# A change to a kernel

A Trainium2 kernel in raw Bass. Each change is traced through the code before it is run; then its result is given, and at the end why.

## The inputs

The reference program's inputs, by name, type and shape:

~~~text
x: float32 [4, 256, 256]
ctx_512: float32 [4, 256, 64]
g_xattn: float32 [1]
g_ffn: float32 [1]
L0_xattn_W0: float32 [8, 64, 32]
L0_xattn_a_self0: float32 [8, 32]
L0_xattn_a_neigh0: float32 [8, 32]
L0_xattn_b0: float32 [8, 32]
L0_xattn_W1: float32 [8, 256, 32]
L0_xattn_a_self1: float32 [8, 32]
L0_xattn_a_neigh1: float32 [8, 32]
L0_xattn_b1: float32 [8, 32]
L0_ffn_router_w: float32 [16, 256]
L0_ffn_router_bias: float32 [16]
L0_ffn_Wu: float32 [16, 256, 128]
L0_ffn_Wg: float32 [16, 256, 128]
L0_ffn_Wd: float32 [16, 128, 256]
L0_ffn_Su: float32 [1, 256, 256]
L0_ffn_Sg: float32 [1, 256, 256]
L0_ffn_Sd: float32 [1, 256, 256]
~~~

## The kernel

This version passes the check below. Parts that the changes do not touch are left out, as marked.

~~~python
from contextlib import ExitStack
import concourse.bass as bass
from concourse import mybir
F32 = mybir.dt.float32
F32R = mybir.dt.float32r
U32 = mybir.dt.uint32
ALU = mybir.AluOpType
ACT = mybir.ActivationFunctionType
AX = mybir.AxisListType
P = 128
HEADS, F_OUT = 8, 32
# ... lines 12 to 22 stand in the diff
LO_ROW = 32
UNITS = ((0, 0), (1, 0), (2, 0), (0, 1), (3, 0), (1, 1), (2, 1), (3, 1))
MASK_SLOT = {-1: 0, 0: 1, 1: 2, 2: 3}
SLOT = {u: k for k, u in enumerate(UNITS)}
GROUPS = 4
def flamingo_block(nc, x, ctx_t, gates, w0, w1, a_self, a_neigh, b0, b1, router_t, router_bias,
                   wu, wg, su, sg, wd, sd, out):
    B, N, D = x.shape
    T = N // P
    C = D // P
    HF = HEADS * F_OUT
    HO = F_OUT + 1
    F_IN = ctx_t.shape[1]
    LAYERS = 2
    NU = len(UNITS)
    x_view = x.rearrange("g (t p) d -> g p t d", p=P)
    out_view = out.rearrange("g (t p) d -> g p t d", p=P)
    with ExitStack() as ctx:
        def sb(name, shape, dt=F32):
            return ctx.enter_context(nc.sbuf_tensor(name, shape, dt))
        def psum(name, shape):
            return ctx.enter_context(nc.psum_tensor(name, shape, F32))
# ... lines 45 to 59 stand in the diff
        a_bc = [[sb(f"a{i}_{n}", [P, HF]) for n in ("self", "neigh")] for i in range(LAYERS)]
        gate_raw = sb("gate_raw", [P, 2])
        gate = sb("gate", [P, 2])
        rt_raw = sb("rt_raw", [P, C, EXPERTS])
# ... lines 64 to 77 left out
        x_max = sb("x_max", [P, B, T])
        x_less = sb("x_less", [P, T, D])
# ... lines 80 to 97 stand in the diff
        z_pos = sb("z_pos", [P, T, HF])
        att = sb("att", [P, T, HF])
        h1_t = sb("h1_t", [P, 2, C, N])
# ... lines 101 to 103 left out
        x_hi = sb("x_hi", [P, B, C, N], F32R)
        x_lo = sb("x_lo", [P, B, C, N], F32R)
# ... lines 106 to 115 left out
        comb_rows = sb("comb_rows", [64, B, N], F32R)
        y_out = x_hat
# ... lines 118 to 129 stand in the diff
        gat_landed = [sem(f"gat{i}_landed") for i in range(LAYERS)]
        router_landed = sem("router_landed")
        up_landed = [sem(f"up_landed{i}") for i in range(STEPS // LOT)]
        down_landed = sem("down_landed")
        out_stored = sem("out_stored")
        pool_const, const_ready = sem("pool_const"), sem("const_ready")
        gate_ready, sel_ready, rt_ready = sem("gate_ready"), sem("sel_ready"), sem("rt_ready")
        gat_ready, masks_ready = sem("gat_ready"), sem("masks_ready")
        up_hi_ready, up_ready = sem("up_hi_ready"), sem("up_ready")
        dve_step, pool_step = sem("dve_step"), sem("pool_step")
# ... lines 140 to 150 stand in the diff
        xhat_ready, xhat_turned = sem("xhat_ready"), sem("xhat_turned")
        hi_ready, lo_ready = sem("hi_ready"), sem("lo_ready")
        logits_ready, rexp_in, rexp_out = sem("logits_ready"), sem("rexp_in"), sem("rexp_out")
        comb_ready, comb_turned, comb_rows_ready = (sem("comb_ready"), sem("comb_turned"),
                                                    sem("comb_rows_ready"))
        dve_ffn = sem("dve_ffn")
        up_done, comb_spread, tanh_done = sem("up_done"), sem("comb_spread"), sem("tanh_done")
        ug_read, hid_ready, down_done, y_ready = (sem("ug_read"), sem("hid_ready"),
                                                  sem("down_done"), sem("y_ready"))
# ... lines 160 to 162 left out
        def graph_after(k, layer):
            a, i = unit(k)
            return a if i == layer else None
        @block.sync
        def _(sp):
            def load_graph(a):
                sp.dma_start(x_res[:, a], x_view[a]).then_inc(x_landed[a], 16)
                sp.dma_start(xc_t[0:F_IN, a, :], ctx_t[a]).then_inc(ctx_landed[a], 16)
            load_graph(0)
            sp.dma_start(w_raw[0][0:F_IN], w0.rearrange("(c p) n -> p c n", p=F_IN)).then_inc(gat_landed[0], 16)
            sp.dma_start(a_bc[0][0][:], a_self[0].partition_broadcast(P)).then_inc(gat_landed[0], 16)
            sp.dma_start(a_bc[0][1][:], a_neigh[0].partition_broadcast(P)).then_inc(gat_landed[0], 16)
            sp.dma_start(w_raw[0][F_IN:F_IN + 1, 0, :], b0.partition_broadcast(1)).then_inc(gat_landed[0], 16)
            load_graph(1)
            sp.dma_start(gate_raw[:], gates.partition_broadcast(P)).then_inc(gates_landed, 16)
            load_graph(2)
# ... lines 179 to 185 stand in the diff
            for n, first in enumerate(range(0, STEPS, LOT)):
                if first >= RAW_SLOTS:
                    sp.wait_ge(up_ready, first - RAW_SLOTS + LOT)
                for k, (routed, shared) in enumerate(((wu, su), (wg, sg))):
# ... lines 190 to 202 left out
            sp.wait_ge(out_stored, 16 * B)
        @block.gpsimd
        def _(pool):
            steps = [0]
            def link(ins):
                ins.then_inc(pool_step, 1)
                steps[0] += 1
                pool.wait_ge(pool_step, steps[0])
            pool.memset(ident[:], 0.0).then_inc(pool_const, 1)
# ... lines 212 to 228 stand in the diff
                if a:
                    pool.wait_ge(mask_ready, a)
                for t in range(T):
                    pool.tensor_scalar(x_less[:, t], x_res[:, a, t], x_max[:, a, t:t + 1], None, ALU.subtract)
# ... lines 233 to 236 left out
            def less_gate(a):
                if a == 0:
                    pool.wait_ge(gate_ready, 1)
                for t in range(T):
# ... lines 241 to 252 stand in the diff
            def split(e):
                pool.wait_ge(up_landed[e // LOT], 32 if (e // LOT + 1) * LOT <= EXPERTS else 64)
                raw = up_raw[:, e % RAW_SLOTS]
                pool.tensor_copy(up_hi[:, e], raw).then_inc(up_hi_ready, 1)
                pool.wait_ge(up_hi_ready, e + 1)
                pool.tensor_tensor(up_lo[:, e], raw, up_hi[:, e].bitcast(F32),
                                   ALU.subtract).then_inc(up_ready, 1)
            splits = iter(range(STEPS))
            for k in range(-1, NU + 1):
                if k in MASK_SLOT:
                    mask_scale(MASK_SLOT[k])
                if k + 1 < NU:
# ... lines 265 to 270 stand in the diff
                                                base=-off, pattern=[[-1, EXPERTS], [0, P]],
                                                channel_multiplier=1))
                    pool.tensor_copy(sel[:], sel_f).then_inc(sel_ready, 1)
                if graph_after(k - 1, 1) is not None:
                    norm_rstd(graph_after(k - 1, 1))
                if k >= 0:
                    for _ in range(3):
                        e = next(splits, None)
                        if e is not None:
                            split(e)
        @block.scalar
        def _(act):
# ... lines 283 to 315 stand in the diff
                    act.wait_ge(elu_sum, k)
                act.activation(z_exp[:], z[:], ACT.Exp)
                act.activation(z_pos[:], z[:], ACT.Relu).then_inc(elu_act, 1)
            def evict_h1(a):
# ... lines 320 to 326 stand in the diff
                if a:
                    act.wait_ge(mask_turned, a)
                for t in range(T):
                    last = act.activation(mask[:, t], x_less[:, t], ACT.Exp, scale=m_scale[:, a, t:t + 1])
# ... lines 331 to 365 stand in the diff
                if n >= 2:
                    act.wait_ge(ug_read, n - 1)
                act.activation(th[:, e % 2], ps_ug[e % UG_BANKS][:, 0, :], ACT.Tanh, scale=0.5
# ... lines 369 to 380 left out
        def _(dve):
            marks = [0, 0]
            def mark(ins):
                ins.then_inc(dve_step, 1)
                marks[0] += 1
            def settle():
                dve.wait_ge(dve_step, marks[0])
            def link(ins):
# ... lines 389 to 408 stand in the diff
                    K = F_IN
                mark(dve.memset(w_rows[i][:], 0.0))
                dve.wait_ge(gat_landed[i], 64)
                prod = w_prod[0:K, 0:c, :]
                for side, (a, factor) in enumerate(((a_bc[i][0], 1.0 - SLOPE), (a_bc[i][1], 1.0))):
# ... lines 414 to 417 left out
                    for cc in range(c):
                        to = w_rows[i][0:K, cc, side, :].rearrange("p (g q) -> p g q", g=GROUPS)[:, :, 0:8]
                        of = w_score[0:K, cc, :].rearrange("p (v g) -> p g v", v=2)
                        last = dve.tensor_scalar(to.rearrange("p g (v r) -> p g v r", v=2),
# ... lines 422 to 428 left out
            def moments(src, of_var, ready):
# ... lines 430 to 435 left out
                dve.tensor_scalar(of_var, meanvar[:, :, 1], EPS, None, ALU.add).then_inc(ready, 1)
            def mask_stats(a):
                dve.wait_ge(x_landed[a], 16)
                dve.tensor_reduce(x_max[:, a], x_res[:, a], AX.X, ALU.max).then_inc(x_max_ready, 1)
                moments(x_res[:, a], m_var[:, a], m_var_ready)
            def row_biases(k):
                dve.wait_ge(rows_ready, k + 1)
                if k == 0:
                    dve.wait_ge(masks_ready, 1)
# ... lines 445 to 473 stand in the diff
                dve.tensor_tensor(z[:].rearrange("p t (h o) -> p t h o", h=HEADS), pv[:, :, :, 0:F_OUT],
                                  inv_sum[:].unsqueeze(3).to_broadcast([P, T, HEADS, F_OUT]), ALU.mult
                                  ).then_inc(z_done, 1)
            def add_elu(k):
                a, i = UNITS[k]
                dve.wait_ge(elu_act, k + 1)
                turned = sum(1 for b, l in UNITS[:k] if l == 0)
                if turned:
                    dve.wait_ge(z_turned, turned)
                dve.scalar_tensor_tensor(att[:], z_exp[:], 1.0, z_pos[:], ALU.min, ALU.add).then_inc(elu_sum, 1)
                if i == 1:
                    dve.wait_ge(elu_sum, k + 1)
                    dve.wait_ge(xg_ready, a + 1)
                    dve.scalar_tensor_tensor(x_res[:, a], att[:], gate[:, 0:1], x_res[:, a],
                                             ALU.mult, ALU.add).then_inc(x2_ready, 1)
            def norm_stats(a):
                dve.wait_ge(x2_ready, a + 1)
                moments(x_res[:, a], n_var[:, a], n_var_ready)
            def hat(a):
# ... lines 493 to 495 left out
                for t in range(T):
                    last = dve.tensor_scalar(x_hat[:, t], x_res[:, a, t], meanvar[:, t, 0:1],
                                             n_rstd[:, a, t:t + 1], ALU.subtract, ALU.mult)
# ... lines 499 to 505 stand in the diff
                dve.wait_ge(router_landed, 32)
                link(dve.tensor_copy(rt_hi[:], rt_raw[:]))
                dve.tensor_tensor(rt_lo[:], rt_raw[:], rt_hi[:].bitcast(F32), ALU.subtract).then_inc(rt_ready, 1)
            def top_two_in(a):
                logits = ps_mix[:, 0:T * EXPERTS].rearrange("p (t e) -> p t e", t=T)
                dve.wait_ge(logits_ready, a + 1)
                mark(dve.tensor_reduce(logit_max[:], logits, AX.X, ALU.max))
                link(dve.tensor_tensor(biased[:], logits, rbias[:].unsqueeze(1).to_broadcast([P, T, EXPERTS]),
                                       ALU.add))
                dve.tensor_tensor(r_exp[:], logits, logit_max[:].unsqueeze(2).to_broadcast([P, T, EXPERTS]),
                                  ALU.subtract).then_inc(rexp_in, 1)
            def top_two(a):
                for t in range(T):
                    mark(dve.max(top8[:, t], biased[:, t]))
                settle()
                for t in range(T):
                    mark(dve.max_index(top_at[:, t], top8[:, t], biased[:, t]))
                settle()
                link(dve.tensor_copy(top_at_f[:], top_at[:]))
            def weigh(a):
# ... lines 526 to 538 left out
                dve.scalar_tensor_tensor(combine[:], picked[:], 0.5,
                                         r_inv[:].unsqueeze(2).to_broadcast([P, T, EXPERTS]),
                                         ALU.mult, ALU.mult).then_inc(comb_ready, 1)
            def combine_rows(a):
                dve.wait_ge(comb_turned, a + 1)
                rows = ps_mix[0:EXPERTS, 0:N]
                link(dve.tensor_copy(comb_rows[0:EXPERTS, a], rows))
                dve.tensor_tensor(comb_rows[LO_ROW:LO_ROW + EXPERTS, a], rows,
                                  comb_rows[0:EXPERTS, a].bitcast(F32), ALU.subtract
                                  ).then_inc(comb_rows_ready, 1)
# ... lines 549 to 576 stand in the diff
                dve.wait_ge(tanh_done, n + 1)
                dve.scalar_tensor_tensor(hid[:, e % 2], th[:, e % 2], 1.0, u, ALU.add, ALU.mult
# ... lines 579 to 583 left out
                if e < EXPERTS:
                    dve.tensor_tensor(hid[:, e % 2], hid[:, e % 2], gt, ALU.mult).then_inc(ug_read, 1)
# ... lines 586 to 592 left out
            def final(g):
                dve.wait_ge(down_done, STEPS * (g + 1))
                if g:
                    dve.wait_ge(out_stored, 16 * g)
# ... lines 597 to 606 stand in the diff
                for h in range(HEADS):
                    edge(k, h)
                    task(k, h)
            for g in range(B):
                for e in range(STEPS):
                    step(g, e)
                    if g == 0 and e < 2 * HEADS:
                        task(NU + e // HEADS, e % HEADS)
# ... lines 615 to 625 stand in the diff
                        last = pe.transpose(ps_mix[:, c * N + t * P:c * N + (t + 1) * P],
                                            src[:, t, c * P:(c + 1) * P], ident[:])
# ... lines 628 to 634 stand in the diff
                pe.wait_ge(gat_ready, i + 1)
                if i == 0:
                    pe.wait_ge(ctx_landed[a], 16)
# ... lines 638 to 644 stand in the diff
                        src = xc_t[:, a, :] if i == 0 else h1_t[:, a % 2, c, :]
                        last = pe.matmul(ps_rows[:, side], w_rows[i][:, c, side, :], src,
                                         start=(c == 0), stop=(c == chunks - 1))
                last.then_inc(rows_ready, 1)
# ... lines 649 to 707 stand in the diff
                    for j, (c, l, r) in enumerate(todo):
                        last = pe.matmul(ps_mix[:, t * EXPERTS:(t + 1) * EXPERTS], l[:, a, c, t * P:(t + 1) * P],
                                         r[:, c, :], start=(j == 0), stop=(j == len(todo) - 1))
# ... lines 711 to 717 stand in the diff
            def task(k, h):
                before, after = k - 1, k + 1
                gone, routed = graph_after(before, 1), graph_after(before - 1, 1)
# ... lines 721 to 738 stand in the diff
                    pe.wait_ge(up_ready, e + 1)
                if e == 0:
                    pe.wait_ge(lo_ready, g + 1)
                if n >= UG_BANKS:
                    pe.wait_ge(ug_read, n - UG_BANKS + 1)
                for k in range(2):
                    parts = [(up_hi, x_hi), (up_hi, x_lo), (up_lo, x_hi)]
                    todo = [(c, w, m) for c in range(C) for w, m in parts]
                    for j, (c, w, m) in enumerate(todo):
                        last = pe.matmul(ps_ug[e % UG_BANKS][:, k, :], w[:, e, k, c * P:(c + 1) * P],
                                         m[:, g, c, :], start=(j == 0), stop=(j == len(todo) - 1))
                last.then_inc(up_done, 1)
            def spread_combine(g, e):
# ... lines 752 to 757 left out
                for k in range(2):
                    last = pe.matmul(ps_comb[:, k, :], sel[:, e + k, :], comb_rows[:, g], start=True, stop=True)
                last.then_inc(comb_spread, 1)
            def down(g, e):
# ... lines 762 to 766 left out
                if e == 0:
                    if g:
# ... lines 769 to 793 stand in the diff
                        spread_combine(g, e)
# ... lines 795 to 842 left out
~~~

## The check

Each version is built for the chip and then run in the instruction-level simulator with its race detector on. The run must end, and the outputs must be finite and agree with the reference within bounds. A version can fail by a data race, a semaphore race, a deadlock, NaN or inf, wrong values, a read of memory that it has not written, or a refusal by the build. The simulator fills memory that was never written with NaN and refuses most reads of bytes that still belong to an earlier tile. The race detector takes semaphore waits and drains, with what follows from them, as order. Queue order serves between TensorE's matmuls and transposes, except in the row-tile case below; on another engine it does not order a compute instruction's write after an earlier compute instruction's read, whatever the distance. It also counts as data races, when nothing orders them, two engines on one PSUM bank and 32-partition quadrant, reads included; two matmuls from different row tiles of one tiling mode into one bank and quadrant; and two Pool instructions in which different Q7 cores both read or both write the same 16 partitions, the cores being counted from each operand's start partition. A wait on an engine's compute instruction covers its earlier compute instructions. Most reads of SBUF or PSUM bytes last written under another tensor's name are refused, padding included.

## Change 1, to the kernel above

~~~diff
--- before.py
+++ after.py
@@ -12,11 +12,12 @@
 SLOPE = 0.2
 MASK_SCALE = 1.0e10
 EPS = 1.0e-5
-HALF_ROOM = 38.0
+ROOM = 36.0
 OFF = 1.0e30
 EXPERTS, SHARED = 16, 2
 STEPS = EXPERTS + SHARED
 UG_BANKS = 3
+PAIRS = HEADS // 2
 LAG = 2
 LOT = 3
 RAW_SLOTS = 3
@@ -45,15 +46,20 @@
         def sem(name):
             return ctx.enter_context(nc.semaphore(name))
         ident = sb("ident", [P, P])
-        ones = sb("ones", [1, P])
-        pick = sb("pick", [P, HEADS])
+        pick = sb("pick", [P, 3, HEADS])
         sel = sb("sel", [64, EXPERTS, P], F32R)
         expert_id = sb("expert_id", [P, EXPERTS])
         minus_half = sb("minus_half", [P, T])
+        sel_row = sb("sel_row", [P, HEADS, P], F32R)
         r_mask = sb("r_mask", [P, 2])
-        b_mask = sb("b_mask", [P, 4])
+        kind = sb("kind", [P, 3])
+        of_head = sb("of_head", [P, HEADS])
+        t_scale = sb("t_scale", [P, 1])
+        t_room = sb("t_room", [P, 1])
+        of_s = sb("of_s", [P, 1])
+        of_top = sb("of_top", [P, 1])
         w_raw = [sb("w0_raw", [F_IN + 1, 1, HF]), sb("w1_raw", [P, C, HF])]
-        b1_row = sb("b1_row", [1, HF])
+        b1_bc = sb("b1_bc", [P, HF])
         w_rows = [sb("w0_rows", [F_IN + 1, 1, 2, P]), sb("w1_rows", [P, C, 2, P])]
         w_score = sb("w_score", [P, C, HEADS])
         w_prod = sb("w_prod", [P, C, HF])
@@ -80,18 +86,21 @@
         mask = sb("mask", [P, T, D])
         mask_t = sb("mask_t", [P, B, C, N])
         row_max = sb("row_max", [P, 2])
-        over = sb("over", [P, 1])
-        room = sb("room", [P, 1])
-        d_bias = sb("d_bias", [P, 1])
+        both = sb("both", [P, 1])
+        top = sb("top", [P, 1])
+        top_of = sb("top_of", [P, 1])
+        t_bias = sb("t_bias", [P, 1])
         r_bias = sb("r_bias", [P, 2])
-        b_bias = sb("b_bias", [P, 4])
-        rows_e = sb("rows_e", [P, 3, N])
-        rows_h = sb("rows_h", [P, 3, N], F32R)
-        rows_rb = sb("rows_rb", [P, 3, N], F32R)
-        rows_d = sb("rows_d", [P, N])
-        d_nat = sb("d_nat", [P, 2, C, HEADS])
+        rows_e = sb("rows_e", [P, N])
+        rows_h = sb("rows_h", [P, N], F32R)
+        rows_r = sb("rows_r", [P, 2, N], F32R)
+        rows_t = sb("rows_t", [P, N])
+        rows_q = sb("rows_q", [P, N])
+        t_nat = sb("t_nat", [P, 2, C, 3, HEADS])
+        feat_raw = sb("feat_raw", [P, C, HF])
         feat = sb("feat", [P, 2, C, HEADS, HO])
         prob = sb("prob", [P, 4, C, N])
+        pv_t = sb("pv_t", [P, PAIRS, N])
         inv_sum = sb("inv_sum", [P, T, HEADS])
         z = sb("z", [P, T, HF])
         z_exp = sb("z_exp", [P, T, HF])
@@ -118,12 +127,15 @@
         ffn_room = mask_t[:].rearrange("p a c n -> p (a c) n")
         hid, th, hid_out = ffn_room[:, 0:2], ffn_room[:, 2:4], ffn_room[:, 4:7]
         sel_f = down_w[0:64, 0:EXPERTS // 2].rearrange("p a (e q) -> p (a e) q", q=P)
-        ps_edge = [psum(f"ps_edge{i}", [P, 2, N]) for i in range(3)]
+        ps_edge = [psum(f"ps_edge{i}", [P, 2, N]) for i in range(2)]
         ps_rows = psum("ps_rows", [P, 2, N])
         ps_feat = psum("ps_feat", [P, C, HF])
-        ps_pv = psum("ps_pv", [P, T, 512])
-        ps_mix = psum("ps_mix", [P, 512])
-        ps_ug, ps_comb, ps_acc = ps_edge, ps_rows, ps_feat
+        ps_pv = psum("ps_pv", [P, PAIRS, N])
+        ps_nat = psum("ps_nat", [P, T, 512])
+        ps_mix = ps_nat[:, 0, :]
+        ps_ug = ps_edge + [ps_feat]
+        ps_comb = ps_rows
+        ps_acc = ps_pv[:, 0:T, :]
         x_landed = [sem(f"x{a}_landed") for a in range(B)]
         ctx_landed = [sem(f"ctx{a}_landed") for a in range(B)]
         gates_landed = sem("gates_landed")
@@ -140,11 +152,14 @@
         m_var_ready, x_max_ready, m_scale_ready = sem("m_var_ready"), sem("x_max_ready"), sem("m_scale_ready")
         mask_ready, mask_turned, mask_t_ready = sem("mask_ready"), sem("mask_turned"), sem("mask_t_ready")
         xg_ready = sem("xg_ready")
-        rows_ready, feat_ps, r_bias_ready, bias_ready = (sem("rows_ready"), sem("feat_ps"),
-                                                         sem("r_bias_ready"), sem("bias_ready"))
-        rows_exp, rb_ready, d_rows_ready = sem("rows_exp"), sem("rb_ready"), sem("d_rows_ready")
-        feat_ready, d_ps, d_ready = sem("feat_ready"), sem("d_ps"), sem("d_ready")
-        edge_ready, p_done, pv_done = sem("edge_ready"), sem("p_done"), sem("pv_done")
+        rows_ready, feat_ps, r_bias_ready, t_bias_ready = (sem("rows_ready"), sem("feat_ps"),
+                                                           sem("r_bias_ready"), sem("t_bias_ready"))
+        rows_exp, rows_r_ready, rows_t_ready = sem("rows_exp"), sem("rows_r_ready"), sem("rows_t_ready")
+        rows_q_ready, t_ps, t_nat_ready = sem("rows_q_ready"), sem("t_ps"), sem("t_nat_ready")
+        raw_ready, weight_ready, feat_ready = sem("raw_ready"), sem("weight_ready"), sem("feat_ready")
+        pv_zeroed, edge_ready, p_done, pv_done = (sem("pv_zeroed"), sem("edge_ready"), sem("p_done"),
+                                                  sem("pv_done"))
+        pv_out, pv_turned = sem("pv_out"), sem("pv_turned")
         z_done, elu_act, elu_sum, z_turned, h1_ready = (sem("z_done"), sem("elu_act"), sem("elu_sum"),
                                                         sem("z_turned"), sem("h1_ready"))
         x2_ready, n_var_ready, n_rstd_ready = sem("x2_ready"), sem("n_var_ready"), sem("n_rstd_ready")
@@ -179,7 +194,7 @@
             sp.dma_start(w_raw[1][:], w1.rearrange("(c p) n -> p c n", p=P)).then_inc(gat_landed[1], 16)
             sp.dma_start(a_bc[1][0][:], a_self[1].partition_broadcast(P)).then_inc(gat_landed[1], 16)
             sp.dma_start(a_bc[1][1][:], a_neigh[1].partition_broadcast(P)).then_inc(gat_landed[1], 16)
-            sp.dma_start(b1_row[:], b1.partition_broadcast(1)).then_inc(gat_landed[1], 16)
+            sp.dma_start(b1_bc[:], b1.partition_broadcast(P)).then_inc(gat_landed[1], 16)
             load_graph(3)
             sp.dma_start(rt_raw[:], router_t.rearrange("(c p) e -> p c e", p=P)).then_inc(router_landed, 16)
             sp.dma_start(rbias[:], router_bias.partition_broadcast(P)).then_inc(router_landed, 16)
@@ -212,17 +227,16 @@
             pool.memset(pick[:], 0.0).then_inc(pool_const, 1)
             pool.memset(sel_f, 0.0).then_inc(pool_const, 1)
             pool.memset(minus_half[:], -0.5).then_inc(const_ready, 1)
-            pool.memset(ones[:], 1.0).then_inc(const_ready, 1)
-            pool.memset(feat[:, :, :, :, F_OUT:HO], 1.0).then_inc(const_ready, 1)
             pool.memset(comb_rows[:].bitcast(F32), 0.0).then_inc(const_ready, 1)
             pool.wait_ge(pool_const, 3)
             pool.affine_select(out=ident[:], in_=ident[:], compare_op=ALU.not_equal, fill=1.0, base=0,
                                pattern=[[-1, P]], channel_multiplier=1).then_inc(const_ready, 1)
             pool.affine_select(out=pick[:], in_=pick[:], compare_op=ALU.not_equal, fill=1.0, base=0,
-                               pattern=[[-4, 2], [-32, GROUPS]], channel_multiplier=1).then_inc(const_ready, 1)
+                               pattern=[[-1, 3], [-4, 2], [-32, GROUPS]], channel_multiplier=1
+                               ).then_inc(const_ready, 1)
             pool.iota(expert_id[:], pattern=[[1, EXPERTS]], base=0, channel_multiplier=0,
                       allow_small_or_imprecise_dtypes=True).then_inc(const_ready, 1)
-            pool.wait_ge(const_ready, 8)
+            pool.wait_ge(const_ready, 6)
             def mask_scale(a):
                 pool.wait_ge(x_landed[a], 16)
                 pool.wait_ge(x_max_ready, a + 1)
@@ -241,12 +255,26 @@
                     last = pool.tensor_scalar(x_res[:, a, t], x_res[:, a, t], gate[:, 0:1], None, ALU.subtract)
                 last.then_inc(xg_ready, 1)
             def rows_split(k):
-                for r in range(3):
-                    pool.wait_ge(rows_exp, 3 * k + r + 1)
-                    if k and r == 0:
-                        pool.wait_ge(edge_ready, HEADS * k)
-                    pool.tensor_tensor(rows_rb[:, r], rows_e[:, r], rows_h[:, r].bitcast(F32), ALU.subtract
-                                       ).then_inc(rb_ready, 1)
+                pool.wait_ge(rows_exp, k + 1)
+                if k >= 2:
+                    pool.wait_ge(edge_ready, PAIRS * (k - 1))
+                pool.tensor_tensor(rows_r[:, k % 2], rows_e[:], rows_h[:].bitcast(F32), ALU.subtract
+                                   ).then_inc(rows_r_ready, 1)
+            def scale_features(k):
+                i = UNITS[k][1]
+                pool.wait_ge(raw_ready, k + 1)
+                raw = feat_raw[:].rearrange("p c (h o) -> p c h o", h=HEADS)
+                if i == 1:
+                    pool.wait_ge(gat_landed[1], 64)
+                    link(pool.tensor_tensor(feat_raw[:], feat_raw[:],
+                                            b1_bc[:].unsqueeze(1).to_broadcast([P, C, HF]), ALU.add))
+                pool.wait_ge(weight_ready, k + 1)
+                if k >= 2:
+                    pool.wait_ge(pv_done, PAIRS * (k - 1))
+                weight = feat[:, k % 2, :, :, F_OUT:HO]
+                pool.tensor_tensor(feat[:, k % 2, :, :, 0:F_OUT], raw,
+                                   weight.to_broadcast([P, C, HEADS, F_OUT]), ALU.mult
+                                   ).then_inc(feat_ready, 1)
             def norm_rstd(a):
                 pool.wait_ge(n_var_ready, a + 1)
                 pool.tensor_tensor(n_rstd[:, a], n_var[:, a], minus_half[:], ALU.pow).then_inc(n_rstd_ready, 1)
@@ -265,6 +293,8 @@
                     rows_split(k + 1)
                 if k in MASK_SLOT:
                     less_gate(MASK_SLOT[k])
+                if k + 1 < NU:
+                    scale_features(k + 1)
                 if k == -1:
                     for half, off in enumerate((0, LO_ROW)):
                         link(pool.affine_select(out=sel_f, in_=sel_f, compare_op=ALU.not_equal, fill=1.0,
@@ -283,33 +313,36 @@
             def row_exps(k):
                 act.wait_ge(r_bias_ready, k + 1)
                 if k:
-                    act.wait_ge(rb_ready, 3 * k)
-                act.activation(rows_e[:, 0], ps_rows[:, 0], ACT.Exp, bias=r_bias[:, 0:1])
-                act.activation(rows_h[:, 0], ps_rows[:, 0], ACT.Exp, bias=r_bias[:, 1:2]).then_inc(rows_exp, 1)
-                act.wait_ge(bias_ready, k + 1)
-                for v in range(2):
-                    act.activation(rows_e[:, 1 + v], ps_rows[:, 1], ACT.Exp, bias=b_bias[:, v:v + 1])
-                    act.activation(rows_h[:, 1 + v], ps_rows[:, 1], ACT.Exp, bias=b_bias[:, 2 + v:3 + v]
-                                   ).then_inc(rows_exp, 1)
+                    act.wait_ge(rows_r_ready, k)
+                act.activation(rows_e[:], ps_rows[:, 0], ACT.Exp, bias=r_bias[:, 0:1])
+                act.activation(rows_h[:], ps_rows[:, 0], ACT.Exp, bias=r_bias[:, 1:2]).then_inc(rows_exp, 1)
+                act.wait_ge(t_bias_ready, k + 1)
+                act.activation(rows_t[:], ps_rows[:, 1], ACT.Relu, bias=t_bias[:, 0:1], scale=t_scale[:, 0:1]
+                               ).then_inc(rows_t_ready, 1)
+                act.wait_ge(rows_t_ready, k + 1)
                 if k:
-                    act.wait_ge(d_ps, k)
-                act.activation(rows_d[:], ps_rows[:, 1], ACT.Exp, bias=d_bias[:, 0:1], scale=SLOPE
-                               ).then_inc(d_rows_ready, 1)
+                    act.wait_ge(t_ps, k)
+                act.activation(rows_q[:], rows_t[:], ACT.Exp, bias=t_room[:, 0:1], scale=-1.0
+                               ).then_inc(rows_q_ready, 1)
             def evict_features(k):
                 act.wait_ge(feat_ps, k + 1)
-                if k == 0:
-                    act.wait_ge(const_ready, 8)
-                if k >= 2:
-                    act.wait_ge(pv_done, HEADS * (k - 1))
-                act.activation(feat[:, k % 2, :, :, 0:F_OUT],
-                               ps_feat[:].rearrange("p c (h o) -> p c h o", h=HEADS), ACT.Copy
-                               ).then_inc(feat_ready, 1)
-            def evict_d(k):
-                act.wait_ge(d_ps, k + 1)
+                if k:
+                    act.wait_ge(feat_ready, k)
+                act.activation(feat_raw[:], ps_feat[:], ACT.Copy).then_inc(raw_ready, 1)
+            def evict_t(k):
+                act.wait_ge(t_ps, k + 1)
                 if k >= 2:
                     act.wait_ge(p_done, HEADS * (k - 1))
-                act.activation(d_nat[:, k % 2].rearrange("p c h -> p (c h)"), ps_mix[:, 0:C * HEADS], ACT.Copy
-                               ).then_inc(d_ready, 1)
+                    act.wait_ge(weight_ready, k - 1)
+                act.activation(t_nat[:, k % 2].rearrange("p c j h -> p (c j h)"),
+                               ps_nat[:, 1, 0:C * 3 * HEADS], ACT.Copy).then_inc(t_nat_ready, 1)
+            def evict_pv(k):
+                act.wait_ge(pv_done, PAIRS * (k + 1))
+                if k:
+                    act.wait_ge(pv_turned, k)
+                for half in range(2):
+                    last = act.activation(pv_t[:, 2 * half:2 * half + 2], ps_pv[:, 2 * half:2 * half + 2], ACT.Copy)
+                last.then_inc(pv_out, 1)
             def elu(k):
                 act.wait_ge(z_done, k + 1)
                 if k:
@@ -320,7 +353,7 @@
                 act.wait_ge(z_turned, a + 1)
                 if a >= 2:
                     act.wait_ge(feat_ps, SLOT[(a - 2, 1)] + 1)
-                act.activation(h1_t[:, a % 2].rearrange("p c n -> p (c n)"), ps_mix[:], ACT.Copy, bias=-1.0
+                act.activation(h1_t[:, a % 2].rearrange("p c n -> p (c n)"), ps_mix, ACT.Copy, bias=-1.0
                                ).then_inc(h1_ready, 1)
             def mask_exp(a):
                 act.wait_ge(m_scale_ready, a + 1)
@@ -331,35 +364,38 @@
                 last.then_inc(mask_ready, 1)
             def evict_mask(a):
                 act.wait_ge(mask_turned, a + 1)
-                act.activation(mask_t[:, a].rearrange("p c n -> p (c n)"), ps_mix[:], ACT.Copy
+                act.activation(mask_t[:, a].rearrange("p c n -> p (c n)"), ps_mix, ACT.Copy
                                ).then_inc(mask_t_ready, 1)
             def high(a):
                 act.wait_ge(xhat_turned, a + 1)
-                act.activation(x_hi[:, a].rearrange("p c n -> p (c n)"), ps_mix[:], ACT.Copy
+                act.activation(x_hi[:, a].rearrange("p c n -> p (c n)"), ps_mix, ACT.Copy
                                ).then_inc(hi_ready, 1)
             def route_exp(a):
                 act.wait_ge(rexp_in, a + 1)
                 act.activation(r_exp[:], r_exp[:], ACT.Exp).then_inc(rexp_out, 1)
             def task(k, h):
                 before, after = k - 1, k + 1
+                gone, routed = graph_after(before, 1), graph_after(before - 1, 1)
+                if h == 0 and 0 <= before < NU:
+                    evict_pv(before)
                 if h == 0 and 0 <= after < NU:
                     evict_features(after)
-                if h == 1 and 0 <= before < NU:
-                    elu(before)
                 if h == 2 and 0 <= after < NU:
                     row_exps(after)
-                if h == 3 and graph_after(before, 0) is not None:
+                if h == 2 and routed is not None:
+                    route_exp(routed)
+                if h == 3 and 0 <= before < NU:
+                    elu(before)
+                if h == 4 and 0 <= after < NU:
+                    evict_t(after)
+                if h == 5 and graph_after(before, 0) is not None:
                     evict_h1(graph_after(before, 0))
-                if h == 4 and 0 <= after < NU:
-                    evict_d(after)
-                if h == 5 and graph_after(before, 1) is not None:
-                    high(graph_after(before, 1))
                 if h == 5 and k in MASK_SLOT:
                     mask_exp(MASK_SLOT[k])
                 if h == 6 and k in MASK_SLOT:
                     evict_mask(MASK_SLOT[k])
-                if h == 1 and graph_after(before - 1, 1) is not None:
-                    route_exp(graph_after(before - 1, 1))
+                if h == 7 and gone is not None:
+                    high(gone)
             def gate_tanh(g, e):
                 n = STEPS * g + e
                 act.wait_ge(up_done, n + 1)
@@ -389,20 +425,25 @@
                 mark(ins)
                 settle()
             def row_masks():
-                dve.wait_ge(const_ready, 8)
+                dve.wait_ge(const_ready, 6)
                 cols = ident[:].rearrange("p (g q) -> p g q", g=GROUPS)
-                low_r = cols[:, :, 0:8].rearrange("p g (s b) -> p g s b", b=2)[:, :, :, 1]
-                mark(dve.tensor_reduce(r_mask[:, 1:2], low_r, AX.XY, ALU.add))
-                for v in range(2):
-                    mark(dve.tensor_reduce(b_mask[:, v:v + 1], cols[:, :, 4 * v:4 * v + 4], AX.XY, ALU.add))
-                    mark(dve.tensor_reduce(b_mask[:, 2 + v:3 + v], cols[:, :, 4 * v + 2:4 * v + 4], AX.XY, ALU.add))
+                rows = cols[:, :, 0:8].rearrange("p g (v j) -> p g v j", j=4)
+                for j in range(3):
+                    mark(dve.tensor_reduce(kind[:, j:j + 1], rows[:, :, :, j], AX.XY, ALU.add))
+                mark(dve.tensor_tensor(of_head[:], pick[:, 0, :], pick[:, 1, :], ALU.add))
                 settle()
-                for m, less in ((r_mask[:, 1:2], HALF_ROOM), (b_mask[:], -HALF_ROOM)):
-                    mark(dve.tensor_scalar(m, m, 1.0, OFF, ALU.subtract, ALU.mult))
+                mark(dve.tensor_copy(sel_row[:], of_head[:].unsqueeze(2).to_broadcast([P, HEADS, P])))
+                mark(dve.memset(r_mask[:, 0:1], ROOM))
+                mark(dve.tensor_scalar(r_mask[:, 1:2], kind[:, 1:2], 1.0, OFF, ALU.subtract, ALU.mult))
+                mark(dve.tensor_scalar(t_scale[:], kind[:, 0:1], 1.0 - SLOPE, None, ALU.mult))
+                mark(dve.tensor_tensor(of_s[:], kind[:, 0:1], kind[:, 1:2], ALU.subtract))
+                mark(dve.tensor_tensor(of_top[:], kind[:, 1:2], kind[:, 2:3], ALU.add))
+                mark(dve.memset(t_room[:], ROOM))
                 settle()
-                mark(dve.memset(r_mask[:, 0:1], HALF_ROOM))
-                mark(dve.tensor_scalar(r_mask[:, 1:2], r_mask[:, 1:2], HALF_ROOM, None, ALU.add))
-                dve.tensor_scalar(b_mask[:], b_mask[:], HALF_ROOM, None, ALU.subtract).then_inc(masks_ready, 1)
+                mark(dve.tensor_scalar(r_mask[:, 1:2], r_mask[:, 1:2], ROOM, None, ALU.add))
+                link(dve.tensor_tensor(t_scale[:], t_scale[:], kind[:, 1:2], ALU.subtract))
+                dve.scalar_tensor_tensor(t_scale[:], kind[:, 2:3], -SLOPE, t_scale[:], ALU.mult, ALU.add
+                                         ).then_inc(masks_ready, 1)
             def gat_weights(i):
                 K, c = w_raw[i].shape[0], w_raw[i].shape[1]
                 if i == 0:
@@ -445,29 +486,36 @@
                 link(dve.tensor_reduce(row_max[:], ps_rows[:], AX.X, ALU.max))
                 s, t = row_max[:, 0:1], row_max[:, 1:2]
                 if k:
-                    dve.wait_ge(d_rows_ready, k)
+                    dve.wait_ge(rows_q_ready, k)
                 dve.tensor_scalar(r_bias[:], r_mask[:], s, None, ALU.subtract).then_inc(r_bias_ready, 1)
-                mark(dve.scalar_tensor_tensor(over[:], t, -(1.0 - SLOPE), s, ALU.mult, ALU.subtract))
-                link(dve.tensor_scalar(room[:], t, -SLOPE, 2 * HALF_ROOM, ALU.mult, ALU.add))
-                link(dve.scalar_tensor_tensor(d_bias[:], over[:], 0.0, room[:], ALU.min, ALU.add))
-                dve.tensor_scalar(b_bias[:], b_mask[:], s, d_bias[:, 0:1], ALU.add, ALU.add).then_inc(bias_ready, 1)
+                link(dve.tensor_tensor(both[:], s, t, ALU.add))
+                link(dve.scalar_tensor_tensor(top[:], t, SLOPE, both[:], ALU.mult, ALU.max))
+                link(dve.tensor_tensor(top_of[:], of_top[:], top[:], ALU.mult))
+                dve.scalar_tensor_tensor(t_bias[:], of_s[:], s, top_of[:], ALU.mult, ALU.add
+                                         ).then_inc(t_bias_ready, 1)
+            def feature_weights(k):
+                dve.wait_ge(t_nat_ready, k + 1)
+                if k >= 2:
+                    dve.wait_ge(pv_done, PAIRS * (k - 1))
+                dve.tensor_tensor(feat[:, k % 2, :, :, F_OUT], t_nat[:, k % 2, :, 1, :], t_nat[:, k % 2, :, 2, :],
+                                  ALU.max).then_inc(weight_ready, 1)
             def edge(k, h):
                 a, i = UNITS[k]
                 n = HEADS * k + h
-                dve.wait_ge(edge_ready, n + 1)
+                dve.wait_ge(edge_ready, n // 2 + 1)
                 if h == 0:
-                    dve.wait_ge(d_ready, k + 1)
+                    dve.wait_ge(t_nat_ready, k + 1)
                     dve.wait_ge(mask_t_ready, a + 1)
                 if n >= 4:
-                    dve.wait_ge(pv_done, n - 3)
+                    dve.wait_ge(pv_done, n // 2 - 1)
                 for c in range(C):
-                    last = dve.scalar_tensor_tensor(prob[:, n % 4, c, :], ps_edge[n % 3][:, c, :],
-                                                    d_nat[:, k % 2, c, h:h + 1], mask_t[:, a, c, :],
+                    last = dve.scalar_tensor_tensor(prob[:, n % 4, c, :], ps_edge[n // 2 % 2][:, h % 2, :],
+                                                    t_nat[:, k % 2, c, 0, h:h + 1], mask_t[:, a, c, :],
                                                     ALU.max, ALU.mult)
                 last.then_inc(p_done, 1)
             def normalise(k):
-                dve.wait_ge(pv_done, HEADS * (k + 1))
-                pv = ps_pv[:, :, 0:HEADS * HO].rearrange("p t (h o) -> p t h o", h=HEADS)
+                dve.wait_ge(pv_turned, k + 1)
+                pv = ps_nat[:].rearrange("p t (h o) -> p t h o", h=HEADS)
                 link(dve.reciprocal(inv_sum[:].unsqueeze(3), pv[:, :, :, F_OUT:HO]))
                 if k:
                     dve.wait_ge(elu_act, k)
@@ -499,7 +547,7 @@
                 last.then_inc(xhat_ready, 1)
             def low(a):
                 dve.wait_ge(hi_ready, a + 1)
-                dve.tensor_tensor(x_lo[:, a].rearrange("p c n -> p (c n)"), ps_mix[:],
+                dve.tensor_tensor(x_lo[:, a].rearrange("p c n -> p (c n)"), ps_mix,
                                   x_hi[:, a].rearrange("p c n -> p (c n)").bitcast(F32),
                                   ALU.subtract).then_inc(lo_ready, 1)
             def router_weights():
@@ -549,28 +597,30 @@
             def task(k, h):
                 before, after = k - 1, k + 1
                 gone, routed = graph_after(before, 1), graph_after(before - 1, 1)
-                if h == 0 and 0 <= before < NU:
-                    normalise(before)
+                if h == 0 and routed is not None:
+                    low(routed)
                 if h == 1 and 0 <= after < NU:
                     row_biases(after)
                 if h == 1 and routed is not None:
-                    top_two(routed)
+                    top_two_in(routed)
                 if h == 2 and 0 <= before < NU:
-                    add_elu(before)
-                if h == 3 and gone is not None:
-                    norm_stats(gone)
+                    normalise(before)
                 if h == 3 and k in MASK_SLOT:
                     mask_stats(MASK_SLOT[k])
                 if h == 3 and routed is not None:
+                    top_two(routed)
+                if h == 4 and 0 <= before < NU:
+                    add_elu(before)
+                if h == 4 and routed is not None:
                     weigh(routed)
-                if h == 4 and gone is not None:
+                if h == 5 and 0 <= after < NU:
+                    feature_weights(after)
+                if h == 5 and gone is not None:
+                    norm_stats(gone)
+                if h == 6 and routed is not None:
+                    combine_rows(routed)
+                if h == 6 and gone is not None:
                     hat(gone)
-                if h == 5 and routed is not None:
-                    combine_rows(routed)
-                if h == 5 and gone is not None:
-                    low(gone)
-                if h == 7 and gone is not None:
-                    top_two_in(gone)
             def step(g, e):
                 n = STEPS * g + e
                 u, gt = ps_ug[e % UG_BANKS][:, 0, :], ps_ug[e % UG_BANKS][:, 1, :]
@@ -597,10 +647,12 @@
                 dve.scalar_tensor_tensor(y_out[:], ps_acc[:], gate[:, 1:2], x_res[:, g], ALU.mult, ALU.add
                                          ).then_inc(y_ready, 1)
             dve.memset(xc_t[F_IN:F_IN + 1], 1.0).then_inc(const_ready, 1)
+            dve.memset(ps_pv[:], 0.0).then_inc(pv_zeroed, 1)
             mask_stats(0)
             row_masks()
             gat_weights(0)
             row_biases(0)
+            feature_weights(0)
             gat_weights(1)
             router_weights()
             for k in range(NU):
@@ -615,11 +667,11 @@
                 final(g)
         @block.tensor
         def _(pe):
-            mix_free = [None]
-            def take_mix(sem_of_reader, value):
-                if mix_free[0] is not None:
-                    pe.wait_ge(*mix_free[0])
-                mix_free[0] = (sem_of_reader, value)
+            nat_free = [None, None]
+            def take(bank, sem_of_reader, value):
+                if nat_free[bank] is not None:
+                    pe.wait_ge(*nat_free[bank])
+                nat_free[bank] = (sem_of_reader, value)
             def four_turns(src, done):
                 for t in range(T):
                     for c in range(C):
@@ -628,7 +680,7 @@
                 last.then_inc(done, 1)
             def turn_mask(a):
                 pe.wait_ge(mask_ready, a + 1)
-                take_mix(mask_t_ready, a + 1)
+                take(0, mask_t_ready, a + 1)
                 four_turns(mask, mask_turned)
             def rows(k):
                 a, i = UNITS[k]
@@ -638,7 +690,7 @@
                 else:
                     pe.wait_ge(h1_ready, a + 1)
                 if k:
-                    pe.wait_ge(d_rows_ready, k)
+                    pe.wait_ge(rows_q_ready, k)
                 chunks = w_raw[i].shape[1]
                 for side in range(2):
                     for c in range(chunks):
@@ -649,59 +701,69 @@
             def features(k):
                 a, i = UNITS[k]
                 if k:
-                    pe.wait_ge(feat_ready, k)
+                    pe.wait_ge(raw_ready, k)
                 for t in range(T):
                     if i == 0:
                         last = pe.matmul(ps_feat[:, t], xc_t[:, a, t * P:(t + 1) * P], w_raw[0][:, 0, :],
                                          start=True, stop=True)
                     else:
                         for c in range(C):
-                            pe.matmul(ps_feat[:, t], h1_t[:, a % 2, c, t * P:(t + 1) * P], w_raw[1][:, c, :],
-                                      start=(c == 0), stop=False)
-                        last = pe.matmul(ps_feat[:, t], ones[:], b1_row[:], start=False, stop=True)
+                            last = pe.matmul(ps_feat[:, t], h1_t[:, a % 2, c, t * P:(t + 1) * P], w_raw[1][:, c, :],
+                                             start=(c == 0), stop=(c == C - 1))
                 last.then_inc(feat_ps, 1)
-            def spread_d(k):
-                pe.wait_ge(d_rows_ready, k + 1)
-                take_mix(d_ready, k + 1)
+            def spread_t(k):
+                pe.wait_ge(rows_q_ready, k + 1)
+                take(1, t_nat_ready, k + 1)
+                W = 3 * HEADS
                 for c in range(C):
-                    last = pe.matmul(ps_mix[:, c * HEADS:(c + 1) * HEADS], rows_d[:, c * P:(c + 1) * P], pick[:],
+                    last = pe.matmul(ps_nat[:, 1, c * W:(c + 1) * W], rows_q[:, c * P:(c + 1) * P],
+                                     pick[:].rearrange("p j h -> p (j h)"), start=True, stop=True)
+                last.then_inc(t_ps, 1)
+            def edges(k, j):
+                n = PAIRS * k + j
+                if j == 0:
+                    pe.wait_ge(rows_r_ready, k + 1)
+                if n >= 2:
+                    pe.wait_ge(p_done, 2 * (n - 1))
+                for h in range(2 * j, 2 * j + 2):
+                    last = pe.matmul(ps_edge[n % 2][:, h % 2, :], sel_row[:, h, :], rows_r[:, k % 2, :],
                                      start=True, stop=True)
-                last.then_inc(d_ps, 1)
-            def edges(k, h):
-                n = HEADS * k + h
-                g, v = h % GROUPS, h // GROUPS
-                pe.wait_ge(rb_ready, 3 * k + 2 + v)
-                if n >= 3:
-                    pe.wait_ge(p_done, n - 2)
-                q = slice(32 * g, 32 * g + 8)
-                for c in range(C):
-                    last = pe.matmul(ps_edge[n % 3][:, c, :], rows_rb[q, 1 + v, c * P:(c + 1) * P],
-                                     rows_rb[q, 0, :], start=True, stop=True)
                 last.then_inc(edge_ready, 1)
-            def weighted(k, h):
-                n = HEADS * k + h
-                pe.wait_ge(p_done, n + 1)
-                if h == 0:
+            def weighted(k, j):
+                n = PAIRS * k + j
+                pe.wait_ge(p_done, 2 * (n + 1))
+                if j == 0:
                     pe.wait_ge(feat_ready, k + 1)
                     if k:
-                        pe.wait_ge(z_done, k)
-                for t in range(T):
-                    for c in range(C):
-                        last = pe.matmul(ps_pv[:, t, h * HO:(h + 1) * HO], prob[:, n % 4, c, t * P:(t + 1) * P],
-                                         feat[:, k % 2, c, h, :], start=(c == 0), stop=(c == C - 1))
+                        pe.wait_ge(pv_out, k)
+                    else:
+                        pe.wait_ge(pv_zeroed, 1)
+                for c in range(C):
+                    for h in range(2 * j, 2 * j + 2):
+                        at = 64 * (h % 2)
+                        last = pe.matmul(ps_pv[at:at + HO, j, :], feat[:, k % 2, c, h, :],
+                                         prob[:, (HEADS * k + h) % 4, c, :], start=(c == 0), stop=(c == C - 1))
                 last.then_inc(pv_done, 1)
+            def turn_pv(k):
+                pe.wait_ge(pv_out, k + 1)
+                take(0, z_done, k + 1)
+                take(1, z_done, k + 1)
+                for t in range(T):
+                    for j in range(PAIRS):
+                        last = pe.transpose(ps_nat[:, t, j * P:(j + 1) * P], pv_t[:, j, t * P:(t + 1) * P], ident[:])
+                last.then_inc(pv_turned, 1)
             def turn_z(k, a):
                 pe.wait_ge(elu_sum, k + 1)
-                take_mix(h1_ready, a + 1)
+                take(0, h1_ready, a + 1)
                 four_turns(att, z_turned)
             def turn_hat(a):
                 pe.wait_ge(xhat_ready, a + 1)
-                take_mix(lo_ready, a + 1)
+                take(0, lo_ready, a + 1)
                 four_turns(x_hat, xhat_turned)
             def route(a):
                 if a == 0:
                     pe.wait_ge(rt_ready, 1)
-                take_mix(rexp_in, a + 1)
+                take(0, rexp_in, a + 1)
                 for t in range(T):
                     parts = [(x_hi, rt_hi), (x_lo, rt_hi), (x_hi, rt_lo)]
                     todo = [(c, l, r) for c in range(C) for l, r in parts]
@@ -711,7 +773,7 @@
                 last.then_inc(logits_ready, 1)
             def turn_combine(a):
                 pe.wait_ge(comb_ready, a + 1)
-                take_mix(comb_rows_ready, a + 1)
+                take(0, comb_rows_ready, a + 1)
                 for t in range(T):
                     last = pe.transpose(ps_mix[0:EXPERTS, t * P:(t + 1) * P], combine[:, t, :], ident[:])
                 last.then_inc(comb_turned, 1)
@@ -721,18 +783,20 @@
                 if h == 0 and 0 <= after < NU:
                     rows(after)
                     features(after)
-                if h == 3 and graph_after(before, 0) is not None:
+                if h == 0 and routed is not None:
+                    route(routed)
+                if h == 1 and 0 <= before < NU:
+                    turn_pv(before)
+                if h == 4 and 0 <= after < NU:
+                    spread_t(after)
+                if h == 5 and graph_after(before, 0) is not None:
                     turn_z(before, graph_after(before, 0))
-                if h == 4 and 0 <= after < NU:
-                    spread_d(after)
-                if h == 4 and routed is not None:
+                if h == 5 and routed is not None:
                     turn_combine(routed)
-                if h == 5 and gone is not None:
-                    turn_hat(gone)
                 if h == 6 and k in MASK_SLOT:
                     turn_mask(MASK_SLOT[k])
                 if h == 7 and gone is not None:
-                    route(gone)
+                    turn_hat(gone)
             def up(g, e):
                 n = STEPS * g + e
                 if g == 0:
@@ -769,25 +833,24 @@
                         pe.wait_ge(y_ready, g)
                     else:
                         pe.wait_ge(down_landed, 32)
+                        pe.wait_ge(pv_out, NU)
                 for t in range(T):
                     last = pe.matmul(ps_acc[:, t, :], hid_out[:, e % 3, t * P:(t + 1) * P], down_w[:, e, :],
                                      start=(e == 0 and t == 0), stop=(e == STEPS - 1), skip_group_check=True)
                 last.then_inc(down_done, 1)
-            pe.wait_ge(const_ready, 8)
+            pe.wait_ge(const_ready, 6)
             for h in range(HEADS):
                 task(-1, h)
             edges(0, 0)
-            edges(0, 1)
             for k in range(NU):
-                for h in range(HEADS):
-                    weighted(k, h)
-                    if h % 2 == 0:
-                        for ahead in (h + 2, h + 3):
-                            if ahead < HEADS:
-                                edges(k, ahead)
-                            elif k + 1 < NU:
-                                edges(k + 1, ahead - HEADS)
-                    task(k, h)
+                for j in range(PAIRS):
+                    if j + 1 < PAIRS:
+                        edges(k, j + 1)
+                    elif k + 1 < NU:
+                        edges(k + 1, 0)
+                    task(k, 2 * j)
+                    weighted(k, j)
+                    task(k, 2 * j + 1)
             for g in range(B):
                 for e in range(STEPS):
                     if e % 2 == 0 and e < EXPERTS:
~~~

### Trace

1. The diff in order.
- Constants: `HALF_ROOM` becomes `ROOM = 36.0`; `PAIRS` = 4.
- SBUF: `pick` grows to [P,3,8]. `sel_row`, `kind`, `t_*`, `rows_t/q`, `t_nat`, `feat_raw` and `pv_t` are new. `ones` goes, and `b1_row` becomes `b1_bc`.
- PSUM: two `ps_edge`, `ps_rows`, `ps_feat`, `ps_pv` [P,4,256], `ps_nat` [P,2,512]. `ps_mix`, `ps_ug` and `ps_acc` are views.
- Semaphores: new row, weight and pv names.
- SP: `b1` is broadcast to P.
- Pool: `const_ready` target 6, one row split per unit, `scale_features`.
- ACT: new row exps, `evict_t`, `evict_pv`, new task slots.
- DVE: masks, biases, `feature_weights`, pairwise edge waits, `normalise` from `ps_nat`, new slots.
- PE: `take(bank)`, `spread_t`, selector edges, transposed `weighted`, `turn_pv`, new loop.

2. PSUM space. With N = HF = 256, T = C = 2: edges 2 banks, rows 1, feat 1, pv 4·256·4 = 4096 B = 2, nat 2. The sum is 8, exactly full. SBUF grows by about 6 KiB (`sel_row` 4096, `pv_t` 4096, `feat_raw` 2048, less about 4 KiB of rows and `ones`). The full total cannot be formed from the printed lines.

3. `const_ready`: `minus_half`, `comb_rows`, `ident`, `pick` and `expert_id` give 5, and the DVE memset of `xc_t` makes 6. Each printed waiter asks for 6. ACT's dropped wait guarded `feat` ones, which are gone. The pattern [3],[2],[4] covers 24 = 3·8 elements and sets partition 32g+4v+j at head 4v+g, matching `w_rows`.

4. Is the algebra right? Side 0 carries 0.8·s, so call it s'. The desired weight is max(exp(s'+t), exp(0.2t)).
- Row j=0 gives Q = exp(36 − relu(0.8t+smax)).
- R = exp(36+s'−smax).
- j=1 gives exp(36−top+smax+t); j=2 gives exp(36−top+0.2t). Their max is the feature weight.
- If 0.8t+smax > 0, weight·max(R,Q) is exp(72−top)·max(exp(s'+t), exp(0.2t)). Otherwise Q is e^36 ≥ R and the weight is the 0.2t one, giving the same expression.

`t_scale` = 0.8·kind0 − kind1 − 0.2·kind2 and `t_bias` = of_s·s + of_top·top agree. The largest product is e^72 ≈ 2e31, and 256 terms stay finite. Unpicked partitions hold exp(36), finite, times 0.

5. High/low split. `rows_h` is nonzero only at j=1, so `rows_r` holds the rounded value at j=0 and the remainder at j=1. `of_head` adds just these two. `sel_row` holds exact 0/1.

6. Row chain hazards. `rows_t(k+1)` overwrites what ACT's `rows_q(k)` read, and queue order alone would not order that. DVE waits `rows_q_ready, k` before `r_bias`, and ACT waits `r_bias_ready`: ordered. `row_max` is rewritten before that DVE wait, but `rows_ready` already depends on PE's `rows_q_ready` wait, which follows `t_bias`. `rows_r[k%2]` reuse waits `edge_ready, PAIRS*(k-1)`.

7. DVE setup. `r_mask[:,1:2]` is marked, and the following `link` settles every mark before `masks_ready`. `sel_row` reaches PE through `masks_ready`, `r_bias_ready`, `rows_exp` and `rows_r_ready`.

8. Features. ACT writes `feat_raw` after `feat_ready, k`. Pool adds `b1_bc` after 64 has landed, links, then multiplies after `weight_ready`. The slot `feat[k%2]` waits `pv_done` 4(k−1), through unit k−2, on both DVE and Pool. `t_nat` reuse waits `p_done` and `weight_ready`.

9. Edge and prob counts. For pair n, PE waits `p_done` 2(n−1): n=2 waits 2, n=31 waits 60, so pair n−2 has been read from its bank. DVE at n=4 waits `pv_done` 1, at n=6 waits 2, at n=63 waits 30 (pair 29 freed the slots of heads 58 and 59). Correct for four slots.

10. `weighted`: does `start` spoil the neighbouring head? Outputs are partitions 0..32 and 64..96, quadrants {0,1} and {2,3}. The Trainium skill's PSUM page says `first_mm` clears the bank only in the quadrants written, so alternating the two heads inside c is safe. j=1 clears bits of finished j=0 columns, not data. Both use K=128, hence column tiles of one row tile.

11. `evict_pv` reads all 128 partitions, including 33..63 and 97..127. `dve.memset(ps_pv[:], 0.0)` wrote them; PE waits `pv_zeroed, 1`, and matmuls leave those data alone. Transposed, head h sits at 128j+64(h%2) = 64h, as `normalise` views it, with the sum in column 32.

12. PSUM reuse. Bank 0 of `ps_nat` passes `route`, `turn_pv`, `turn_z`, `turn_combine`, `turn_mask`, `turn_hat`, each taking after its last reader. `low` waits `hi_ready`, so ACT and DVE do not meet. Bank 1 alternates `t_nat_ready` and `z_done`. `ps_feat` as `ps_ug[2]`: PE passed `feat_ready, 8` in `weighted(7,0)`, after the last eviction. `ps_edge`: `p_done, 64`. `ps_acc` waits `pv_out, NU`.

13. Deadlock, unit k. PE issues edges(k,1), task 0, weighted(k,0) [p_done 8k+2], task 1 with `turn_pv`. DVE needs edges(k,1) for heads 2 and 3, then `normalise` needs `pv_turned`, already issued. weighted(k,2) needs head 5, after DVE task 4 `add_elu`, which needs ACT slot 3. `spread_t` in slot 4 needs `z_done` from DVE slot 2. Pool's `norm_rstd` follows `scale_features(k+1)`, whose weight DVE gives in slot 5 before asking `hat` in slot 6. No cycle. Prologue: `feature_weights(0)` gets slot 4 of task(−1) from PE and ACT, neither needing later DVE work.

14. Layer 1 inputs: rows(3) at task(2,0) needs h1 of graph 0, turned at task(1,5); rows(7) at task(6,0) needs task(5,5). `h1_t` reuse: graph 2 at task(3,5) waits `feat_ps` 4, issued at task(2,0).

15. Tail. `route` in task(8,0) needs `low` after DVE `step(0,0)`, which needs up(0,0). PE's placement of `task` relative to `up` is left out. With up first, task(8,1) needs only ACT task(8,0) and DVE task(8,1). `meanvar` and `x_hat` rewrites follow the `hi_ready` wait in `low`.

16. No fault was found. The riskiest new access is ACT's read of the padding partitions of `ps_pv`, closed by `dve.memset(ps_pv[:], 0.0)` with `pe.wait_ge(pv_zeroed, 1)`. Residual doubts are the unseen SBUF total and the left-out tail order. The forecast is a pass.

Verdict before the run: it passes the check (chance of passing: 80 in 100).

### Result

The version passed the check. It also gave the right result on a Trainium2 chip.

## Why change 1 passed

A near version failed with a data race:

~~~text
PsumBankConflict: PSUM bank conflict (core 0): PE WRITE(ps_edge0) and the earlier PE WRITE(ps_edge0) both use PSUM bank 0, partitions 0-31, and nothing orders them: the earlier instruction is PE instruction #11 and engine PE is only synchronized with PE instructions through #6. PSUM collision: two Tensor Engine matmuls from different row tiles (stationary operands at SBUF partitions 0 and 32, tiling mode 32x128) write the same PSUM bank quadrant (partitions 0-127 and 0-127) without ordering. The PE array runs different row tiles of one tiling mode concurrently; on trn2 this is NRT error 1004 (PSUM_COLLISION) at 4 or more fp32 columns per matmul and silently wrong sums at 1-2 columns.
[cut]
~~~

From that version to this one:

~~~diff
--- before.py
+++ after.py
@@ -51,8 +51,8 @@
         expert_id = sb("expert_id", [P, EXPERTS])
         minus_half = sb("minus_half", [P, T])
-        sel_row = sb("sel_row", [P, 2, P], F32R)
+        sel_row = sb("sel_row", [P, HEADS, P], F32R)
         r_mask = sb("r_mask", [P, 2])
         kind = sb("kind", [P, 3])
-        of_half = sb("of_half", [P, 2])
+        of_head = sb("of_head", [P, HEADS])
         t_scale = sb("t_scale", [P, 1])
         t_room = sb("t_room", [P, 1])
@@ -431,9 +431,7 @@
                 for j in range(3):
                     mark(dve.tensor_reduce(kind[:, j:j + 1], rows[:, :, :, j], AX.XY, ALU.add))
-                for v in range(2):
-                    mark(dve.tensor_reduce(of_half[:, v:v + 1], cols[:, :, 4 * v:4 * v + 2], AX.XY, ALU.add))
+                mark(dve.tensor_tensor(of_head[:], pick[:, 0, :], pick[:, 1, :], ALU.add))
                 settle()
-                for v in range(2):
-                    mark(dve.tensor_copy(sel_row[:, v, :], of_half[:, v:v + 1].to_broadcast([P, P])))
+                mark(dve.tensor_copy(sel_row[:], of_head[:].unsqueeze(2).to_broadcast([P, HEADS, P])))
                 mark(dve.memset(r_mask[:, 0:1], ROOM))
                 mark(dve.tensor_scalar(r_mask[:, 1:2], kind[:, 1:2], 1.0, OFF, ALU.subtract, ALU.mult))
@@ -729,7 +727,5 @@
                     pe.wait_ge(p_done, 2 * (n - 1))
                 for h in range(2 * j, 2 * j + 2):
-                    g, v = h % GROUPS, h // GROUPS
-                    q = slice(32 * g, 32 * g + 8)
-                    last = pe.matmul(ps_edge[n % 2][:, h % 2, :], sel_row[q, v, :], rows_r[q, k % 2, :],
+                    last = pe.matmul(ps_edge[n % 2][:, h % 2, :], sel_row[:, h, :], rows_r[:, k % 2, :],
                                      start=True, stop=True)
                 last.then_inc(edge_ready, 1)
~~~

The most fragile place is `edges`. Two heads now share one bank: `ps_edge[n % 2]` is [P, 2, N], 2 × 256 × 4 = 2048 bytes, and nothing waits between the two matmuls. The near version took the operands from `q = slice(32 * g, 32 * g + 8)`, so neighbouring heads used row tiles 32 partitions apart. Its message reports this: stationary operands at partitions 0 and 32, tiling mode 32x128, both writing `ps_edge0`, likely heads 0 and 1.

This version reads `sel_row[:, h, :]` and `rows_r[:, k % 2, :]` over all 128 partitions, so there is one row tile and queue order serves. The head is now chosen by data: `of_head` is `pick[:, 0, :]` plus `pick[:, 1, :]`, one only at partitions 32g+4v and 32g+4v+1. All other rows meet zero, and `rows_r` is finite there.

The rule is in the message and in the Trainium skill's PSUM page: different row tiles must not write one bank and quadrant at once. The kernel before the change also sliced 32-row groups, but `ps_edge[n % 3]` gave each head its own bank, and `p_done` guarded reuse. A chip run of the near version: not run.

The trace in hindsight. The forecast was right. The trace never tested the deciding point, row tiles in `edges`. Step 5 only notes that `sel_row` holds exact 0/1, step 9 counts bank reuse between pairs, and step 10 makes the K=128 argument for `weighted` alone. Step 16 names the `ps_pv` padding read as riskiest; its memset does close that one. Recounted: `p_done` 60 at pair 31 covers pairs 0 to 29, `pv_done` 30 at head 63 covers heads up to 59, and `const_ready` reaches 6. Steps 2 and 15 rested on left-out lines; the pass settles that the SBUF total fits and that the tail order does not hang.

To carry over. When matmuls that slice different 32-partition row groups are packed into one PSUM bank, compare the start partitions of their operands. Without a wait or a drain between them, matmuls of one tiling mode that write the same quadrant of it need one row tile, for example the full 128 rows with a zeroed selector whose unused rows meet finite data.
